# A change to a kernel

A Trainium2 kernel in raw Bass. Each change is traced through the code before it is run; then its result is given, and at the end why.

## The inputs

From the reference program:

~~~python
kernel_name = 'mk_dlrm_tower_d1_rec_r8_291c66'
~~~

The reference program's inputs, by name, type and shape:

~~~text
dense_ctx: float32 [512, 16]
ids: int32 [512, 39]
tbl_0: float32 [12500, 16]
tbl_1: float32 [12500, 16]
tbl_2: float32 [1000, 16]
tbl_3: float32 [1250, 16]
tbl_4: float32 [12500, 16]
tbl_5: float32 [125000, 16]
tbl_6: float32 [1000, 16]
tbl_7: float32 [1250, 16]
tbl_8: float32 [1250, 16]
tbl_9: float32 [1000, 16]
tbl_10: float32 [1250, 16]
tbl_11: float32 [1000, 16]
tbl_12: float32 [12500, 16]
tbl_13: float32 [12500, 16]
tbl_14: float32 [12500, 16]
tbl_15: float32 [1250, 16]
tbl_16: float32 [1000, 16]
tbl_17: float32 [12500, 16]
tbl_18: float32 [1000, 16]
tbl_19: float32 [125000, 16]
tbl_20: float32 [12500, 16]
tbl_21: float32 [1250, 16]
tbl_22: float32 [12500, 16]
tbl_23: float32 [125000, 16]
tbl_24: float32 [125000, 16]
tbl_25: float32 [1250, 16]
tbl_26: float32 [1000, 16]
tbl_27: float32 [1250, 16]
tbl_28: float32 [1000, 16]
tbl_29: float32 [1250, 16]
tbl_30: float32 [125000, 16]
tbl_31: float32 [1250, 16]
tbl_32: float32 [12500, 16]
tbl_33: float32 [125000, 16]
tbl_34: float32 [1000, 16]
tbl_35: float32 [1250, 16]
tbl_36: float32 [125000, 16]
tbl_37: float32 [12500, 16]
tbl_38: float32 [12500, 16]
W_top1: float32 [272, 512]
b_top1: float32 [512]
W_top2: float32 [512, 256]
b_top2: float32 [256]
W_top3: float32 [256, 1]
L0_rec_w0: float32 [39, 39, 128]
L0_rec_w1: float32 [39, 64, 128]
L0_rec_w2: float32 [39, 64, 128]
L0_rec_b0: float32 [128]
L0_rec_b1: float32 [128]
L0_rec_b2: float32 [128]
~~~

## The kernel

This version passes the check below. Lines that stand in the diff are not repeated here, as marked.

~~~python
from contextlib import ExitStack
import numpy as np
import concourse.bass as bass
from concourse import mybir
P = 128
B = 512
F = 39
D = 16
S = 128
HALF = S // 2
DENSE = 16
H1, H2 = 512, 256
NBT = B // P
DC = 4
QPB = D // DC
N = DC * P
# ... lines 17 to 23 stand in the diff
R0_LAST = (len(DELTAS) - (T0 - 1) * DPT) * F
T1 = -(-F // 2)
# ... lines 26 to 35 stand in the diff
L2S = [("L2", g) for g in range(G1)]
# ... lines 37 to 43 stand in the diff
F32 = mybir.dt.float32
# ... lines 45 to 79 stand in the diff
    for t in (2 * g, 2 * g + 1):
        if t < last:
            out.append((t, end if t == last - 1 else full))
    return out
def tower_kernel(nc, ids, tbls, sel, ident, w0a, w0b, w1, w2, biases, wt1, bt1, wt2, bt2, wt3, ctxT, out):
    with ExitStack() as ctx:
        def sb(name, shape, dt=F32):
            return ctx.enter_context(nc.sbuf_tensor(name, shape, dt))
        def psum(name, shape, dt=F32):
            return ctx.enter_context(nc.psum_tensor(name, shape, dt))
        def sem(name):
# ... lines 91 to 97 stand in the diff
        w1_sb = sb("w1_sb", [P, T1, S])
        w2_sb = sb("w2_sb", [P, T1, S])
        high_w = {k: sb(f"high_w_{k}", [P, len(SPLIT[k]), 2, S], F32R) for k in SPLIT}
        low_w = {k: sb(f"low_w_{k}", [P, len(SPLIT[k]), 2, S], F32R) for k in SPLIT}
# ... lines 102 to 120 stand in the diff
        bt1_sb = sb("bt1_sb", [P, H1 // P])
        wt2_sb = sb("wt2_sb", [P, H1 // P, H2])
# ... lines 123 to 137 stand in the diff
        sel_in = sem("sel_in")
        w0_in = sem("w0_in")
        w1_in = sem("w1_in")
        w2_in = sem("w2_in")
        bias_in = sem("bias_in")
        top_in = sem("top_in")
        tile_in = [sem(f"tile_in{t}") for t in range(NBT)]
        gathered = sem("gathered")
        zeroed = sem("zeroed")
        edge_zeroed = sem("edge_zeroed")
        w0_folded = sem("w0_folded")
        high_w_ready = sem("high_w_ready")
        low_w_ready = sem("low_w_ready")
        part0_ready = sem("part0_ready")
        rest_ready = sem("rest_ready")
        part1_ready = sem("part1_ready")
        split = sem("split")
        transposed = sem("transposed")
        xT_ready = sem("xT_ready")
        base_done = sem("base_done")
# ... lines 158 to 175 stand in the diff
        h2_ready = sem("h2_ready")
        y_done = sem("y_done")
        y_ready = sem("y_ready")
        out_written = sem("out_written")
        block = ctx.enter_context(nc.Block())
# ... lines 181 to 196 stand in the diff
                sp.dma_start(w_sb[:, 0:T1 - 1, :],
                             w[0:full1, :].rearrange("(t p) s -> p t s", p=P)).then_inc(s, 16)
                sp.dma_start(w_sb[0:R1_LAST, T1 - 1, :], w[full1:, :]).then_inc(s, 16)
            sp.dma_start(wt1_sb[:, :, :], wt1[0:2 * P, :].rearrange("(t p) n -> p t n", p=P)).then_inc(top_in, 16)
            sp.dma_start(wt1c_sb[:, :], wt1[2 * P:, :]).then_inc(top_in, 16)
            sp.dma_start(bt1_sb[:, :], bt1).then_inc(top_in, 16)
            sp.dma_start(wt2_sb[:, :, :], wt2.rearrange("(t p) n -> p t n", p=P)).then_inc(top_in, 16)
            sp.dma_start(bt2_sb[:, :], bt2).then_inc(top_in, 16)
            sp.dma_start(wt3_sb[:, :], wt3).then_inc(top_in, 16)
            sp.dma_start(ctx_sb[:, :], ctxT).then_inc(top_in, 16)
# ... lines 207 to 218 stand in the diff
                    src = x0_dram[bass.ds(i, 1), bass.ds(2 * t + half, many, 2), :].rearrange("a f n -> (a f) n")
                    sp.dma_start(spread[half * HALF:(half + 1) * HALF, t:t + many, :],
                                 src.unsqueeze(0).to_broadcast([HALF, many, N])).then_inc(spread_in[p], 16)
            store_x0(0)
            sp.wait_ge(edge_zeroed, 1)
            for p in range(PIECES):
                spread_piece(0, p)
            store_x0(1)
            with sp.Fori(1, NCH - 1) as i:
                for p in range(PIECES):
                    spread_piece(i, p)
                store_x0(i + 1)
            for p in range(PIECES):
                spread_piece(NCH - 1, p)
            sp.wait_ge(y_ready, 1)
            sp.dma_start(out.rearrange("b o -> o b"), y_sb[:, :]).then_inc(out_written, 16)
# ... lines 235 to 253 stand in the diff
                for n, g in enumerate(SPLIT[kind]):
                    for j, (t, rows) in enumerate(tiles(kind, g)):
                        last = act.activation(high_w[kind][0:rows, n, j, :], w[0:rows, t, :], ACT.Copy)
# ... lines 257 to 270 stand in the diff
                    act.wait_ge(transposed, i)
                act.activation(parts[:, :, 0, :], x0_of(i), ACT.Copy).then_inc(part0_ready, 1)
            def take_part1(i):
# ... lines 274 to 283 stand in the diff
                act.activation(high[0:rows, split_slot(i, kind, g), 0:k, :],
                               prod[0:rows, slot(i, kind, g), 0:k, :], ACT.Copy).then_inc(high_ready, 1)
            def relu0(i):
# ... lines 287 to 293 stand in the diff
                               bias=bias_sb[0:HALF, 0:1]).then_inc(x1_ready, 1)
                act.activation(r01[HALF:S, :], z0[HALF:S, :], ACT.Relu,
                               bias=bias_sb[HALF:S, 0:1]).then_inc(r01_ready, 1)
            def relu1(i):
                act.wait_ge(mm_done, number(i, "L1", G1 - 1))
                if known(i, 1):
                    act.wait_ge(prod_done, number(i, "L2", G1 - 1))
                act.activation(x2[0:HALF, :], z1[HALF:S, :], ACT.Relu,
                               bias=bias_sb[HALF:S, 1:2]).then_inc(x2_ready, 1)
                act.activation(x2[HALF:S, :], z1[HALF:S, :], ACT.Relu,
                               bias=bias_sb[HALF:S, 1:2]).then_inc(x2_ready, 1)
                act.activation(r01[0:HALF, :], z1[0:HALF, :], ACT.Relu,
# ... lines 306 to 311 stand in the diff
                    take_high(i, "L0", g)
                    if g == 1 and not first:
                        relu1(i - 1)
                if first:
                    relu0(i)
                else:
                    for g in range(G1):
# ... lines 319 to 339 stand in the diff
            split_weights("L1", w1_sb)
            act.wait_ge(w2_in, 32)
            split_weights("L2", w2_sb)
# ... lines 343 to 349 stand in the diff
                one_pass(i)
            one_pass(NCH - 1, last=True)
            relu1(NCH - 1)
            for g in range(G1):
                take_high(NCH, "L2", g)
            relu2(NCH - 1)
# ... lines 356 to 369 stand in the diff
                dve.wait_ge(part0_ready, i + 1)
                dve.tensor_tensor(rest[:, :, :], x0_of(i), parts[:, :, 0, :], ALU.subtract).then_inc(rest_ready, 1)
            def take_part2(i):
                dve.wait_ge(part1_ready, i + 1)
                dve.tensor_tensor(parts[:, :, 2, :], rest[:, :, :], parts[:, :, 1, :],
# ... lines 375 to 403 stand in the diff
                    dve.wait_ge(x1_ready, 2 * (i + 1))
                if g % PIECE == 0:
                    dve.wait_ge(spread_in[g // PIECE], 32 * (i + 1))
                free_slot(i, "L1", g)
                dve.tensor_tensor(prod[:, slot(i, "L1", g), :, :], spread[:, 2 * g:2 * g + 2, :],
                                  x1[:, :].unsqueeze(1).to_broadcast([P, 2, N]),
                                  ALU.mult).then_inc(prod_done, 1)
            def product2(i, g):
                if g == 0:
                    dve.wait_ge(x2_ready, 2 * (i + 1))
                free_slot(i + 1, "L2", g)
# ... lines 415 to 428 stand in the diff
                    if first and (kind, g) == L1S[0]:
                        for x in L0S[-LAG:]:
                            take_low(i, *x)
                    if n >= LAG and not (first and order[n - LAG] in L0S[-LAG:]):
                        take_low(i, *order[n - LAG])
                    if kind == "L0":
                        product0(i, g)
                    elif kind == "L2":
# ... lines 437 to 450 stand in the diff
                    for j, (t, rows) in enumerate(tiles(kind, g)):
# ... lines 452 to 460 stand in the diff
                                  ).then_inc(w0_folded, 1)
            split_weights("L0", w0_sb, 1)
            split_weights("L1", w1_sb, 2)
            split_weights("L2", w2_sb, 3)
            take_rest(0)
            take_part2(0)
            one_pass(0, first=True)
            with dve.Fori(1, NCH - 1) as i:
                one_pass(i)
            one_pass(NCH - 1, last=True)
            for g in range(G1 + LAG):
                if g >= LAG:
# ... lines 473 to 514 stand in the diff
                    if kind == "L0":
                        pe.wait_ge(r01_ready, 2 * i - 1)
                    elif kind == "L1":
# ... lines 518 to 563 stand in the diff
            with pe.Fori(1, NCH - 1) as i:
                one_pass(i)
            one_pass(NCH - 1, last=True)
# ... lines 567 to 575 stand in the diff
                pe.matmul(o, wt1_sb[:, 1, cols], logit2[:, :], start=False, stop=True).then_inc(h1_done, 1)
            for m in range(H2 // P):
# ... lines 578 to 601 stand in the diff
    from concourse.bass_utils import run_bass_kernel_spmd
    a = {k: np.asarray(v) for k, v in inputs.items()}
    bf16 = ml_dtypes.bfloat16
# ... lines 605 to 611 stand in the diff
        "ids": a["ids"],
# ... lines 613 to 619 stand in the diff
        "wt1": np.concatenate([wt1[HALF:S], wt1[:HALF], wt1[S:]], axis=0),
        "bt1": a["b_top1"].reshape(-1, P).T,
        "wt2": a["W_top2"],
        "bt2": a["b_top2"].reshape(-1, P).T,
        "wt3": a["W_top3"].reshape(-1, P).T,
        "ctxT": a["dense_ctx"].T,
    }
    for f in range(F):
        arrays[f"tbl_{f}"] = a[f"tbl_{f}"]
    arrays = {f"{k}_dram": np.ascontiguousarray(v) for k, v in arrays.items()}
    nc = bacc.Bacc("TRN2", target_bir_lowering=False, num_devices=1)
    ap = {k: nc.dram_tensor(k, v.shape, mybir.dt.from_np(v.dtype), kind="ExternalInput").ap()
          for k, v in arrays.items()}
    out = nc.dram_tensor("out_dram", (B, 1), F32, kind="ExternalOutput").ap()
    tower_kernel(nc, ap["ids_dram"], [ap[f"tbl_{f}_dram"] for f in range(F)],
                 *[ap[f"{k}_dram"] for k in ("sel", "ident", "w0a", "w0b", "w1", "w2", "biases",
                                             "wt1", "bt1", "wt2", "bt2", "wt3", "ctxT")], out)
    r = run_bass_kernel_spmd(nc, [arrays], core_ids=[0])
    return r.results[0]["out_dram"]
~~~

## The check

Each version is built for the chip and then run in the instruction-level simulator with its race detector on. The run must end, and the outputs must be finite and agree with the reference within bounds. A version can fail by a data race, a semaphore race, a deadlock, NaN or inf, wrong values, a read of memory that it has not written, or a refusal by the build. The simulator fills memory that was never written with NaN and refuses most reads of bytes that still belong to an earlier tile.

## Change 1, to the kernel above

~~~diff
--- before.py
+++ after.py
@@ -17,7 +17,7 @@
 NCH = NBT * QPB
 PARTS = 3
 SR = PARTS * F
-DELTAS = list(range(1, (F + 1) // 2)) + [0]
+DELTAS = list(range((F + 1) // 2))
 DPT = P // F
 T0 = -(-len(DELTAS) // DPT)
 R0 = DPT * F
@@ -26,10 +26,8 @@
 R1_LAST = (F - (T1 - 1) * 2) * HALF
 G0 = T0 // 2 + T0 % 2
 G1 = T1 // 2
-NSEL = 1 + T0
 RING = 4
-HRING = 2
-BC = 2
+HRING = 3
 LAG = 2
 L0S = [("L0", g) for g in range(G0)]
 L1S = [("L1", g) for g in range(G1)]
@@ -37,7 +35,10 @@
 FIRST, EVERY = L0S + L1S, L0S + L2S + L1S
 PIECE = 2
 PIECES = G1 // PIECE
-SPLIT = {"L0": (0, 3), "L2": (2, 5, 8), "L1": (1, 4, 7)}
+DVE_LOW = {"L0": (1,), "L2": (2, 7), "L1": (2, 7)}
+POOL_LOW = {"L0": (0, 3), "L2": (0, 4, 6, 9), "L1": (1, 4, 5, 6)}
+SPLIT = {k: tuple(sorted(DVE_LOW[k] + POOL_LOW[k])) for k in POOL_LOW}
+GATHERS = {1: range(0, 3), 2: range(3, 7), 3: range(7, 11)}
 ALU = mybir.AluOpType
 ACT = mybir.ActivationFunctionType
 AX = mybir.AxisListType
@@ -45,35 +46,33 @@
 F32R = mybir.dt.float32r
 BF16 = mybir.dt.bfloat16
 I32 = mybir.dt.int32
-def is_split(kind, g):
-    return g in SPLIT[kind]
 def known(i, least):
     return not isinstance(i, int) or i >= least
-def number(i, kind, g, split_only=False):
-    def count(groups):
-        return sum(1 for x in groups if is_split(*x) or not split_only)
+def all_of(i):
+    return FIRST if isinstance(i, int) and i == 0 else L2S if isinstance(i, int) and i == NCH else EVERY
+def among(groups, which):
+    return [(k, g) for k, g in groups if which is None or g in which[k]]
+def number(i, kind, g, which=None):
+    at = among(all_of(i), which).index((kind, g)) + 1
     if isinstance(i, int) and i == 0:
-        return count(FIRST[:FIRST.index((kind, g)) + 1])
-    order = L2S if isinstance(i, int) and i == NCH else EVERY
-    return (i - 1) * count(EVERY) + count(FIRST) + count(order[:order.index((kind, g)) + 1])
-def before(i, kind, g, back, split_only=False):
-    def some(groups):
-        return [x for x in groups if is_split(*x) or not split_only]
-    order = FIRST if isinstance(i, int) and i == 0 else L2S if isinstance(i, int) and i == NCH else EVERY
-    at = some(order).index((kind, g)) - back
+        return at
+    return (i - 1) * len(among(EVERY, which)) + len(among(FIRST, which)) + at
+def before(i, kind, g, back, which=None):
+    order = among(all_of(i), which)
+    at = order.index((kind, g)) - back
     if at >= 0:
-        return (i, *some(order)[at])
+        return (i, *order[at])
     if not known(i, 1):
         return None
-    assert some(FIRST)[at] == some(EVERY)[at]
-    return (i - 1, *some(EVERY)[at])
+    assert among(FIRST, which)[at] == among(EVERY, which)[at]
+    return (i - 1, *among(EVERY, which)[at])
 def slot(i, kind, g):
     return (number(i if isinstance(i, int) else 1, kind, g) - 1) % RING
 def split_slot(i, kind, g):
-    return (number(i if isinstance(i, int) else 1, kind, g, True) - 1) % HRING
-assert len(EVERY) % RING == 0 and G0 % BC == 0 and T1 % 2 == 0 and G1 % PIECE == 0
-assert sum(is_split(*x) for x in EVERY) % HRING == 0
-assert not any(is_split(*x) for x in EVERY[-LAG:])
+    return (number(i if isinstance(i, int) else 1, kind, g, SPLIT) - 1) % HRING
+assert len(EVERY) % RING == 0 and T1 % 2 == 0 and G1 % PIECE == 0
+assert len(among(EVERY, SPLIT)) % HRING == 0
+assert not among(EVERY[-LAG:], DVE_LOW)
 def tiles(kind, g):
     out = []
     last, full, end = (T0, R0, R0_LAST) if kind == "L0" else (T1, P, R1_LAST)
@@ -91,7 +90,7 @@
             return ctx.enter_context(nc.semaphore(name))
         ids_sb = sb("ids_sb", [P, NBT, F], I32)
         emb = sb("emb", [P, NBT, F, D])
-        sel_sb = sb("sel_sb", [SR, NSEL, P], BF16)
+        sel_sb = sb("sel_sb", [SR, R0], BF16)
         ident_sb = sb("ident_sb", [P, P], BF16)
         w0_sb = sb("w0_sb", [R0, T0, S])
         w0m_sb = sb("w0m_sb", [R0, T0, S])
@@ -102,19 +101,19 @@
         bias_sb = sb("bias_sb", [S, 3])
         rest = sb("rest", [P, DC, F])
         parts = sb("parts", [P, DC, PARTS, F], BF16)
-        xT = sb("xT", [SR, 2, N], BF16)
-        x0rep = sb("x0rep", [R0, N])
+        xT = sb("xT", [SR, N], BF16)
+        x0rows = sb("x0rows", [2 * F, N])
+        spread0 = sb("spread0", [P, 2 * G0, N])
         spread = sb("spread", [P, T1, N])
-        x0_dram = nc.dram_tensor("x0_rows", [NCH, F, N], F32, kind="Internal")
-        x1 = sb("x1", [P, N])
-        x2 = sb("x2", [P, N])
+        x0_dram = nc.dram_tensor("x0_rows", [NCH, 2 * F, N], F32, kind="Internal")
         prod = sb("prod", [P, RING, 2, N])
         high = sb("high", [P, HRING, 2, N], F32R)
         low = sb("low", [P, HRING, 2, N], F32R)
         r01 = sb("r01", [P, N])
         r2 = sb("r2", [P, N])
-        acc01 = sb("acc01", [P, NBT, N])
-        acc2 = sb("acc2", [P, NBT, N])
+        fold = sb("fold", [P, N // 2])
+        logit01 = sb("logit01", [P, B])
+        logit2 = sb("logit2", [P, B])
         ctx_sb = sb("ctx_sb", [DENSE, B])
         wt1_sb = sb("wt1_sb", [P, 2, H1])
         wt1c_sb = sb("wt1c_sb", [DENSE, H1])
@@ -123,15 +122,15 @@
         bt2_sb = sb("bt2_sb", [P, H2 // P])
         wt3_sb = sb("wt3_sb", [P, H2 // P])
         y_sb = sb("y_sb", [1, B])
-        logit01, logit2 = spread[:, 0, :], spread[:, 1, :]
-        h1 = spread[:, 2:2 + H1 // P, :]
-        h2 = spread[:, 2 + H1 // P:2 + H1 // P + H2 // P, :]
-        bc = psum("bc", [P, BC, 2, N])
+        h1 = spread[:, 0:H1 // P, :]
+        h2 = spread[:, H1 // P:H1 // P + H2 // P, :]
+        base = psum("base", [P, N])
+        x1 = psum("x1", [P, N])
+        x2 = psum("x2", [P, N])
         z0 = psum("z0", [P, N])
         z1 = psum("z1", [P, N])
         z2 = psum("z2", [P, N])
-        aux = psum("aux", [P, N])
-        auxT = aux[:, :].bitcast(BF16)
+        turned = psum("turned", [P, N], BF16)
         def x0_of(i):
             return emb[:, bass.ds(i // QPB, 1), :, bass.ds((i % QPB) * DC, DC)].rearrange("p a f d -> p (a d) f")
         ids_in = sem("ids_in")
@@ -158,18 +157,18 @@
         x0_ready = sem("x0_ready")
         x0_stored = sem("x0_stored")
         spread_in = [sem(f"spread_in{p}") for p in range(PIECES)]
-        spread_done = sem("spread_done")
+        spread0_in = sem("spread0_in")
         prod_done = sem("prod_done")
         high_ready = sem("high_ready")
-        low_ready = sem("low_ready")
+        dve_low = sem("dve_low")
+        pool_low = sem("pool_low")
         mm_done = sem("mm_done")
         x1_ready = sem("x1_ready")
         x2_ready = sem("x2_ready")
         r01_ready = sem("r01_ready")
         r2_ready = sem("r2_ready")
-        r01_added = sem("r01_added")
-        r2_added = sem("r2_added")
-        logits_ready = sem("logits_ready")
+        r01_free = sem("r01_free")
+        r2_free = sem("r2_free")
         h1_done = sem("h1_done")
         h1_ready = sem("h1_ready")
         h2_done = sem("h2_done")
@@ -181,16 +180,17 @@
         @block.sync
         def _(sp):
             sp.dma_start(ids_sb[:, :, :], ids.rearrange("(t p) f -> p t f", p=P)).then_inc(ids_in, 16)
-            sp.dma_start(sel_sb[:, :, :], sel).then_inc(sel_in, 16)
+            sp.dma_start(sel_sb[:, :], sel).then_inc(sel_in, 16)
             sp.dma_start(ident_sb[:, :], ident).then_inc(sel_in, 16)
             full0 = (T0 - 1) * R0
+            sp.wait_ge(zeroed, 1)
             sp.dma_start(w0_sb[:, 0:T0 - 1, :],
                          w0a[0:full0, :].rearrange("(t p) s -> p t s", p=R0)).then_inc(w0_in, 16)
             sp.dma_start(w0_sb[0:R0_LAST, T0 - 1, :], w0a[full0:, :]).then_inc(w0_in, 16)
-            sp.dma_start(w0m_sb[:, 0:T0 - 1, :],
-                         w0b[0:full0, :].rearrange("(t p) s -> p t s", p=R0)).then_inc(w0_in, 16)
-            sp.wait_ge(zeroed, 1)
-            sp.dma_start(w0m_sb[0:R0_LAST - F, T0 - 1, :], w0b[full0:, :]).then_inc(w0_in, 16)
+            sp.dma_start(w0m_sb[F:R0, 0, :], w0b[0:R0 - F, :]).then_inc(w0_in, 16)
+            sp.dma_start(w0m_sb[:, 1:T0 - 1, :],
+                         w0b[R0 - F:full0 - F, :].rearrange("(t p) s -> p t s", p=R0)).then_inc(w0_in, 16)
+            sp.dma_start(w0m_sb[0:R0_LAST, T0 - 1, :], w0b[full0 - F:, :]).then_inc(w0_in, 16)
             sp.dma_start(bias_sb[:, :], biases).then_inc(bias_in, 16)
             full1 = (T1 - 1) * P
             for w, w_sb, s in ((w1, w1_sb, w1_in), (w2, w2_sb, w2_in)):
@@ -207,12 +207,19 @@
             def store_x0(i):
                 sp.wait_ge(x0_ready, i + 1)
                 sp.dma_start(x0_dram[bass.ds(i, 1), :, :].rearrange("a f n -> (a f) n"),
-                             x0rep[0:F, :]).then_inc(x0_stored, 16)
+                             x0rows[:, :]).then_inc(x0_stored, 16)
+                sp.wait_ge(x0_stored, 16 * (i + 1))
+                if known(i, 1):
+                    sp.wait_ge(prod_done, number(i - 1, "L0", G0 - 1))
+                for j in range(DPT):
+                    many = len(range(j, len(DELTAS), DPT))
+                    row = x0_dram[bass.ds(i, 1), j:j + F, :].rearrange("a f n -> (a f) n")
+                    src = bass.AP(row.tensor, row.offset, [[N, F], [DPT * N, many], [1, N]],
+                                  runtime_checks=row.runtime_checks)
+                    sp.dma_start(spread0[j * F:(j + 1) * F, 0:many, :], src).then_inc(spread0_in, 16)
             def spread_piece(i, p):
                 if known(i, 1):
                     sp.wait_ge(prod_done, number(i, "L2", PIECE * (p + 1) - 1))
-                if p == 0:
-                    sp.wait_ge(x0_stored, 16 * (i + 1))
                 for half in range(2):
                     t = 2 * PIECE * p
                     many = len(range(2 * t + half, min(F, 2 * t + 4 * PIECE), 2))
@@ -235,19 +242,74 @@
             sp.wait_ge(out_written, 16)
         @block.gpsimd
         def _(pool):
-            pool.memset(w0m_sb[:, T0 - 1, :], 0.0).then_inc(zeroed, 1)
+            pool.memset(w0m_sb[:, 0, :], 0.0).then_inc(zeroed, 1)
             pool.wait_ge(zeroed, 1)
             pool.memset(spread[HALF:P, T1 - 1, :], 0.0).then_inc(edge_zeroed, 1)
             pool.wait_ge(edge_zeroed, 1)
             pool.wait_ge(ids_in, 16)
-            for t in range(NBT):
-                for f in range(F):
-                    pool.indirect_dma_start(
-                        out=emb[:, t, f, :], out_offset=None, in_=tbls[f],
-                        in_offset=bass.IndirectOffsetOnAxis(ap=ids_sb[:, t, f:f + 1], axis=0),
-                    ).then_inc(tile_in[t], 16)
+            def gather(t, f):
+                pool.indirect_dma_start(
+                    out=emb[:, t, f, :], out_offset=None, in_=tbls[f],
+                    in_offset=bass.IndirectOffsetOnAxis(ap=ids_sb[:, t, f:f + 1], axis=0),
+                ).then_inc(tile_in[t], 16)
+            def tell_gathered(t):
                 pool.wait_ge(tile_in[t], 16 * F)
                 pool.sem_inc(gathered, 1)
+            def take_low(i, kind, g):
+                if g not in POOL_LOW[kind]:
+                    return
+                pool.wait_ge(high_ready, number(i, kind, g, SPLIT))
+                old = before(i, kind, g, HRING, SPLIT)
+                if old:
+                    pool.wait_ge(mm_done, number(*old))
+                k, rows = len(tiles(kind, g)), tiles(kind, g)[0][1]
+                h = split_slot(i, kind, g)
+                pool.tensor_tensor(low[0:rows, h, 0:k, :], prod[0:rows, slot(i, kind, g), 0:k, :],
+                                   high[0:rows, h, 0:k, :].bitcast(F32), ALU.subtract).then_inc(pool_low, 1)
+            def add(i, r, logit, free):
+                half, sample = N // 2, logit[:, bass.ds((i // QPB) * P, P)]
+                pool.tensor_tensor(fold[:, :], r[:, 0:half], r[:, half:N], ALU.add)
+                pool.tensor_tensor(fold[:, 0:P], fold[:, 0:P], fold[:, P:half], ALU.add)
+                pool.tensor_tensor(sample, sample, fold[:, 0:P], ALU.add).then_inc(free, 1)
+            def add01(i):
+                pool.wait_ge(r01_ready, 2 * (i + 1))
+                add(i, r01, logit01, r01_free)
+            def add2(i):
+                pool.wait_ge(r2_ready, i + 1)
+                add(i, r2, logit2, r2_free)
+            def one_pass(i, first=False):
+                share = [t for t in GATHERS if isinstance(i, int) and i in GATHERS[t]]
+                todo = []
+                for t in share:
+                    n, m = i - GATHERS[t][0], len(GATHERS[t])
+                    todo = [(t, f) for f in range(F * n // m, F * (n + 1) // m)]
+                for t in GATHERS:
+                    if isinstance(i, int) and i == GATHERS[t][-1] + 1:
+                        tell_gathered(t)
+                for kind, g in all_of(i):
+                    take_low(i, kind, g)
+                    if todo:
+                        gather(*todo.pop(0))
+                    if (kind, g) == ("L0", 2) and not first:
+                        add01(i - 1)
+                    if (kind, g) == ("L1", 4) and not first:
+                        add2(i - 1)
+                assert not todo
+            pool.memset(logit01[:, :], 0.0).then_inc(r01_free, 1)
+            pool.memset(logit2[:, :], 0.0).then_inc(r2_free, 1)
+            for f in range(F):
+                gather(0, f)
+            tell_gathered(0)
+            one_pass(0, first=True)
+            ends = GATHERS[NBT - 1][-1] + 2
+            for i in range(1, ends):
+                one_pass(i)
+            with pool.Fori(ends, NCH) as i:
+                one_pass(i)
+            for g in range(G1):
+                take_low(NCH, "L2", g)
+            add01(NCH - 1)
+            add2(NCH - 1)
         @block.scalar
         def _(act):
             def split_weights(kind, w):
@@ -257,14 +319,12 @@
                 last.then_inc(high_w_ready, 1)
             def take_xT(i):
                 act.wait_ge(transposed, i + 1)
-                act.activation(xT[:, bass.ds(i % 2, 1), :].rearrange("p a n -> p (a n)"), auxT[0:SR, 0:N],
-                               ACT.Copy).then_inc(xT_ready, 1)
-            def take_base(i):
+                act.activation(xT[:, :], turned[0:SR, :], ACT.Copy).then_inc(xT_ready, 1)
+            def take_rows(i):
                 act.wait_ge(base_done, i + 1)
                 if known(i, 1):
-                    act.wait_ge(prod_done, number(i - 1, "L0", G0 - 1))
                     act.wait_ge(x0_stored, 16 * i)
-                act.activation(x0rep[:, :], aux[0:R0, :], ACT.Copy).then_inc(x0_ready, 1)
+                act.activation(x0rows[:, :], base[0:2 * F, :], ACT.Copy).then_inc(x0_ready, 1)
             def take_part0(i):
                 act.wait_ge(gathered, (i // QPB) + 1)
                 if known(i, 1):
@@ -274,10 +334,10 @@
                 act.wait_ge(rest_ready, i + 1)
                 act.activation(parts[:, :, 1, :], rest[:, :, :], ACT.Copy).then_inc(part1_ready, 1)
             def take_high(i, kind, g):
-                if not is_split(kind, g):
+                if g not in SPLIT[kind]:
                     return
                 act.wait_ge(prod_done, number(i, kind, g))
-                old = before(i, kind, g, HRING, True)
+                old = before(i, kind, g, HRING, SPLIT)
                 if old:
                     act.wait_ge(mm_done, number(*old))
                 k, rows = len(tiles(kind, g)), tiles(kind, g)[0][1]
@@ -287,7 +347,7 @@
                 act.wait_ge(mm_done, number(i, "L0", G0 - 1))
                 if known(i, 1):
                     act.wait_ge(prod_done, number(i - 1, "L1", G1 - 1))
-                    act.wait_ge(r01_added, i)
+                    act.wait_ge(r01_free, i + 1)
                 act.activation(x1[0:HALF, :], z0[0:HALF, :], ACT.Relu,
                                bias=bias_sb[0:HALF, 0:1]).then_inc(x1_ready, 1)
                 act.activation(x1[HALF:S, :], z0[0:HALF, :], ACT.Relu,
@@ -306,6 +366,7 @@
                                bias=bias_sb[0:HALF, 1:2]).then_inc(r01_ready, 1)
             def relu2(i):
                 act.wait_ge(mm_done, number(i + 1, "L2", G1 - 1))
+                act.wait_ge(r2_free, i + 1)
                 act.activation(r2[:, :], z2[:, :], ACT.Relu, bias=bias_sb[:, 2:3]).then_inc(r2_ready, 1)
             def one_pass(i, first=False, last=False):
                 for g in range(G0):
@@ -319,21 +380,27 @@
                         take_high(i, "L2", g)
                         if g == 2:
                             relu0(i)
-                        if g == 4 and not last:
+                        if last:
+                            continue
+                        if g == 0:
                             take_part0(i + 1)
-                        if g == 6 and not last:
+                        if g == 3:
                             take_part1(i + 1)
+                        if g == 6:
+                            take_xT(i + 1)
+                        if g == 9:
+                            take_rows(i + 1)
+                if first:
+                    take_part0(i + 1)
+                    take_part1(i + 1)
                 for g in range(G1):
-                    if first and g == 0:
-                        take_part0(i + 1)
-                        take_part1(i + 1)
                     take_high(i, "L1", g)
-                    if g == 2 and not first:
+                    if first and g == 3:
+                        take_xT(i + 1)
+                    if first and g == 6:
+                        take_rows(i + 1)
+                    if not first and g == 2:
                         relu2(i - 1)
-                    if g == 4 and not last:
-                        take_xT(i + 1)
-                    if g == 6 and not last:
-                        take_base(i + 1)
             act.wait_ge(w0_folded, T0)
             split_weights("L0", w0_sb)
             act.wait_ge(w1_in, 32)
@@ -343,7 +410,7 @@
             take_part0(0)
             take_part1(0)
             take_xT(0)
-            take_base(0)
+            take_rows(0)
             act.wait_ge(bias_in, 16)
             one_pass(0, first=True)
             with act.Fori(1, NCH - 1) as i:
@@ -356,14 +423,14 @@
             act.wait_ge(top_in, 16 * 7)
             for m in range(H1 // P):
                 act.wait_ge(h1_done, m + 1)
-                act.activation(h1[:, m, :], bc[:, m // 2, m % 2, :], ACT.Relu,
+                act.activation(h1[:, m, :], (z0, z1, z2, x1)[m][:, :], ACT.Relu,
                                bias=bt1_sb[:, m:m + 1]).then_inc(h1_ready, 1)
             for m in range(H2 // P):
                 act.wait_ge(h2_done, m + 1)
-                act.activation(h2[:, m, :], (z0, z1)[m][:, :], ACT.Relu,
+                act.activation(h2[:, m, :], (x2, base)[m][:, :], ACT.Relu,
                                bias=bt2_sb[:, m:m + 1]).then_inc(h2_ready, 1)
             act.wait_ge(y_done, 1)
-            act.activation(y_sb[:, :], z2[0:1, :], ACT.Copy).then_inc(y_ready, 1)
+            act.activation(y_sb[:, :], z0[0:1, :], ACT.Copy).then_inc(y_ready, 1)
         @block.vector
         def _(dve):
             def take_rest(i):
@@ -375,29 +442,33 @@
                                   ALU.subtract).then_inc(split, 1)
             def free_slot(i, kind, g):
                 old = before(i, kind, g, RING)
-                if old and is_split(*old[1:]):
-                    dve.wait_ge(low_ready, number(*old, True))
-                elif old:
-                    dve.wait_ge(mm_done, number(*old))
+                if old:
+                    _, k, at = old
+                    if at in DVE_LOW[k]:
+                        dve.wait_ge(dve_low, number(*old, DVE_LOW))
+                    elif at in POOL_LOW[k]:
+                        dve.wait_ge(pool_low, number(*old, POOL_LOW))
+                    else:
+                        dve.wait_ge(mm_done, number(*old))
             def take_low(i, kind, g):
-                if not is_split(kind, g):
+                if g not in DVE_LOW[kind]:
                     return
-                dve.wait_ge(high_ready, number(i, kind, g, True))
-                old = before(i, kind, g, HRING, True)
+                dve.wait_ge(high_ready, number(i, kind, g, SPLIT))
+                old = before(i, kind, g, HRING, SPLIT)
                 if old:
                     dve.wait_ge(mm_done, number(*old))
                 k, rows = len(tiles(kind, g)), tiles(kind, g)[0][1]
                 h = split_slot(i, kind, g)
                 dve.tensor_tensor(low[0:rows, h, 0:k, :], prod[0:rows, slot(i, kind, g), 0:k, :],
-                                  high[0:rows, h, 0:k, :].bitcast(F32), ALU.subtract).then_inc(low_ready, 1)
+                                  high[0:rows, h, 0:k, :].bitcast(F32), ALU.subtract).then_inc(dve_low, 1)
             def product0(i, g):
-                dve.wait_ge(spread_done, i * G0 + g + 1)
                 if g == 0:
                     dve.wait_ge(x0_ready, i + 1)
+                    dve.wait_ge(spread0_in, 16 * DPT * (i + 1))
                 free_slot(i, "L0", g)
                 k, rows = len(tiles("L0", g)), tiles("L0", g)[0][1]
-                dve.tensor_tensor(prod[0:rows, slot(i, "L0", g), 0:k, :], bc[0:rows, g % BC, 0:k, :],
-                                  x0rep[0:rows, :].unsqueeze(1).to_broadcast([rows, k, N]),
+                dve.tensor_tensor(prod[0:rows, slot(i, "L0", g), 0:k, :], spread0[0:rows, 2 * g:2 * g + k, :],
+                                  base[0:rows, :].unsqueeze(1).to_broadcast([rows, k, N]),
                                   ALU.mult).then_inc(prod_done, 1)
             def product1(i, g):
                 if g == 0:
@@ -415,14 +486,6 @@
                 dve.tensor_tensor(prod[:, slot(i + 1, "L2", g), :, :], spread[:, 2 * g:2 * g + 2, :],
                                   x2[:, :].unsqueeze(1).to_broadcast([P, 2, N]),
                                   ALU.mult).then_inc(prod_done, 1)
-            def add01(i):
-                dve.wait_ge(r01_ready, 2 * (i + 1))
-                a = acc01[:, bass.ds(i // QPB, 1), :].rearrange("p a n -> p (a n)")
-                dve.tensor_tensor(a, a, r01[:, :], ALU.add).then_inc(r01_added, 1)
-            def add2(i):
-                dve.wait_ge(r2_ready, i + 1)
-                a = acc2[:, bass.ds(i // QPB, 1), :].rearrange("p a n -> p (a n)")
-                dve.tensor_tensor(a, a, r2[:, :], ALU.add).then_inc(r2_added, 1)
             def one_pass(i, first=False, last=False):
                 order = FIRST if first else EVERY
                 for n, (kind, g) in enumerate(order):
@@ -437,14 +500,10 @@
                         product2(i - 1, g)
                     else:
                         product1(i, g)
-                    if (kind, g) == ("L2", 1):
-                        add01(i - 1)
-                    if (kind, g) == (("L1", 0) if first else ("L2", 4)) and not last:
+                    if (kind, g) == (("L1", 0) if first else ("L2", 1)) and not last:
                         take_rest(i + 1)
-                    if (kind, g) == (("L1", 1) if first else ("L2", 7)) and not last:
+                    if (kind, g) == (("L1", 1) if first else ("L2", 4)) and not last:
                         take_part2(i + 1)
-                    if (kind, g) == ("L1", 6) and not first:
-                        add2(i - 1)
             def split_weights(kind, w, done):
                 dve.wait_ge(high_w_ready, done)
                 for n, g in enumerate(SPLIT[kind]):
@@ -452,9 +511,7 @@
                         last = dve.tensor_tensor(low_w[kind][0:rows, n, j, :], w[0:rows, t, :],
                                                  high_w[kind][0:rows, n, j, :].bitcast(F32), ALU.subtract)
                 last.then_inc(low_w_ready, 1)
-            dve.memset(acc01[:, :, :], 0.0)
-            dve.memset(acc2[:, :, :], 0.0)
-            dve.wait_ge(w0_in, 16 * 4)
+            dve.wait_ge(w0_in, 16 * 5)
             for t in range(T0):
                 r = R0_LAST if t == T0 - 1 else R0
                 dve.tensor_tensor(w0_sb[0:r, t, :], w0_sb[0:r, t, :], w0m_sb[0:r, t, :], ALU.add
@@ -473,42 +530,22 @@
                     take_low(NCH, "L2", g - LAG)
                 if g < G1:
                     product2(NCH - 1, g)
-                if g == 1:
-                    add01(NCH - 1)
-            dve.wait_ge(r01_added, NCH)
-            dve.tensor_reduce(logit01.rearrange("p (t b) -> p t b", b=P),
-                              acc01[:, :, :].rearrange("p t (d b) -> p t b d", d=DC), AX.X, ALU.add
-                              ).then_inc(logits_ready, 1)
-            add2(NCH - 1)
-            dve.wait_ge(r2_added, NCH)
-            dve.tensor_reduce(logit2.rearrange("p (t b) -> p t b", b=P),
-                              acc2[:, :, :].rearrange("p t (d b) -> p t b d", d=DC), AX.X, ALU.add
-                              ).then_inc(logits_ready, 1)
         @block.tensor
         def _(pe):
             def turn(i):
                 pe.wait_ge(split, i + 1)
                 if known(i, 1):
-                    pe.wait_ge(x0_ready, i)
+                    pe.wait_ge(xT_ready, i)
                 for d in range(DC):
-                    last = pe.transpose(auxT[0:SR, d * P:(d + 1) * P],
+                    last = pe.transpose(turned[0:SR, d * P:(d + 1) * P],
                                         parts[:, d, :, :].rearrange("p a f -> p (a f)"), ident_sb[:, :])
                 last.then_inc(transposed, 1)
-            def chosen(i, m, rows, dst):
-                return pe.matmul(dst, sel_sb[:, m, 0:rows],
-                                 xT[:, bass.ds(i % 2, 1), :].rearrange("p a n -> p (a n)"), start=True, stop=True)
-            def base(i):
+            def make_base(i):
                 pe.wait_ge(xT_ready, i + 1)
-                chosen(i, 0, R0, aux[0:R0, :]).then_inc(base_done, 1)
-            def spread_rows(i, g):
-                if g < BC:
-                    if known(i, 1):
-                        pe.wait_ge(prod_done, number(i - 1, "L0", G0 - BC + g))
-                else:
-                    pe.wait_ge(prod_done, number(i, "L0", g - BC))
-                for j, (t, rows) in enumerate(tiles("L0", g)):
-                    last = chosen(i, 1 + t, rows, bc[0:rows, g % BC, j, :])
-                last.then_inc(spread_done, 1)
+                if known(i, 1):
+                    pe.wait_ge(x0_ready, i)
+                    pe.wait_ge(prod_done, number(i - 1, "L0", G0 - 1))
+                pe.matmul(base[0:R0, :], sel_sb[:, :], xT[:, :], start=True, stop=True).then_inc(base_done, 1)
             def sum_group(i, kind, g):
                 z, w = {"L0": (z0, w0_sb), "L1": (z1, w1_sb), "L2": (z2, w2_sb)}[kind]
                 if g == 0 and known(i, 1):
@@ -518,46 +555,45 @@
                         pe.wait_ge(r01_ready, 2 * i)
                 count = T0 if kind == "L0" else T1
                 rows_of = tiles(kind, g)
-                if not is_split(kind, g):
+                if g not in SPLIT[kind]:
                     pe.wait_ge(prod_done, number(i, kind, g))
                     for j, (t, rows) in enumerate(rows_of):
                         last = pe.matmul(z[:, :], w[0:rows, t, :], prod[0:rows, slot(i, kind, g), j, :],
                                          start=(t == 0), stop=(t == count - 1))
                 else:
                     n, h = SPLIT[kind].index(g), split_slot(i, kind, g)
-                    pe.wait_ge(high_ready, number(i, kind, g, True))
+                    pe.wait_ge(high_ready, number(i, kind, g, SPLIT))
                     for j, (t, rows) in enumerate(rows_of):
                         for v in (high_w, low_w):
                             pe.matmul(z[:, :], v[kind][0:rows, n, j, :], high[0:rows, h, j, :],
                                       start=(t == 0 and v is high_w), stop=False)
-                    pe.wait_ge(low_ready, number(i, kind, g, True))
+                    if g in DVE_LOW[kind]:
+                        pe.wait_ge(dve_low, number(i, kind, g, DVE_LOW))
+                    else:
+                        pe.wait_ge(pool_low, number(i, kind, g, POOL_LOW))
                     for j, (t, rows) in enumerate(rows_of):
                         last = pe.matmul(z[:, :], high_w[kind][0:rows, n, j, :], low[0:rows, h, j, :],
                                          start=False, stop=(t == count - 1))
                 last.then_inc(mm_done, 1)
             def one_pass(i, first=False, last=False):
                 for g in range(G0):
-                    if g + BC < G0:
-                        spread_rows(i, g + BC)
                     sum_group(i, "L0", g)
                 if not first:
                     for g in range(G1):
                         sum_group(i, "L2", g)
+                        if g == 3 and not last:
+                            turn(i + 1)
+                        if g == 6 and not last:
+                            make_base(i + 1)
                 for g in range(G1):
                     sum_group(i, "L1", g)
-                    if last:
-                        continue
-                    if g == 1:
+                    if first and g == 1:
                         turn(i + 1)
-                    if g == 3:
-                        base(i + 1)
-                    if g in (4, 5):
-                        spread_rows(i + 1, g - 4)
+                    if first and g == 3:
+                        make_base(i + 1)
             pe.wait_ge(sel_in, 32)
             turn(0)
-            base(0)
-            for g in range(BC):
-                spread_rows(0, g)
+            make_base(0)
             pe.wait_ge(w0_folded, T0)
             pe.wait_ge(low_w_ready, 3)
             one_pass(0, first=True)
@@ -567,9 +603,10 @@
             for g in range(G1):
                 sum_group(NCH, "L2", g)
             pe.wait_ge(top_in, 16 * 7)
-            pe.wait_ge(logits_ready, 2)
+            pe.wait_ge(r01_free, NCH + 1)
+            pe.wait_ge(r2_free, NCH + 1)
             for m in range(H1 // P):
-                o = bc[:, m // 2, m % 2, :]
+                o = (z0, z1, z2, x1)[m][:, :]
                 cols = slice(m * P, (m + 1) * P)
                 pe.matmul(o, wt1c_sb[:, cols], ctx_sb[:, :], start=True, stop=False)
                 pe.matmul(o, wt1_sb[:, 0, cols], logit01[:, :], start=False, stop=False)
@@ -578,24 +615,16 @@
                 for k in range(H1 // P):
                     if m == 0:
                         pe.wait_ge(h1_ready, k + 1)
-                    last = pe.matmul((z0, z1)[m][:, :], wt2_sb[:, k, m * P:(m + 1) * P], h1[:, k, :],
+                    last = pe.matmul((x2, base)[m][:, :], wt2_sb[:, k, m * P:(m + 1) * P], h1[:, k, :],
                                      start=(k == 0), stop=(k == H1 // P - 1))
                 last.then_inc(h2_done, 1)
             for k in range(H2 // P):
                 pe.wait_ge(h2_ready, k + 1)
-                last = pe.matmul(z2[0:1, :], wt3_sb[:, k:k + 1], h2[:, k, :],
+                last = pe.matmul(z0[0:1, :], wt3_sb[:, k:k + 1], h2[:, k, :],
                                  start=(k == 0), stop=(k == H2 // P - 1))
             last.then_inc(y_done, 1)
 def selection(bf16):
-    take = np.zeros((NSEL, P), np.int64)
-    take[0, :] = np.arange(P) % F
-    for t in range(T0):
-        for j in range(DPT):
-            n = t * DPT + j
-            if n < len(DELTAS):
-                take[1 + t, j * F:(j + 1) * F] = (np.arange(F) + DELTAS[n]) % F
-    rows = np.arange(SR) % F
-    return (rows[:, None, None] == take[None, :, :]).astype(bf16)
+    return (np.arange(SR)[:, None] % F == np.arange(R0)[None, :] % F).astype(bf16)
 def kernel(**inputs):
     import ml_dtypes
     import concourse.bacc as bacc
@@ -605,7 +634,6 @@
     fields = np.arange(F)
     h_of = np.concatenate([fields for _ in DELTAS])
     k_of = np.concatenate([(fields + d) % F for d in DELTAS])
-    mirrored = (len(DELTAS) - 1) * F
     swap = np.concatenate([np.arange(HALF, S), np.arange(HALF)])
     wt1 = a["W_top1"]
     arrays = {
@@ -613,7 +641,7 @@
         "sel": selection(bf16),
         "ident": np.eye(P).astype(bf16),
         "w0a": a["L0_rec_w0"][h_of, k_of],
-        "w0b": a["L0_rec_w0"][k_of, h_of][:mirrored],
+        "w0b": a["L0_rec_w0"][k_of, h_of][F:],
         "w1": a["L0_rec_w1"].reshape(F * HALF, S)[:, swap],
         "w2": a["L0_rec_w2"].reshape(F * HALF, S),
         "biases": np.stack([a["L0_rec_b0"], a["L0_rec_b1"][swap], a["L0_rec_b2"]], axis=1),
~~~

### Trace

1. Hunks in order:
- Constants: `DELTAS = range(20)`, so T0=7, R0=117, R0_LAST=78, G0=4, G1=10, NCH=16. HRING=3. SPLIT is divided into DVE_LOW and POOL_LOW; GATHERS is new.
- Numbering helpers take a `which` filter.
- SBUF: `sel_sb`, single `xT`, `x0rows`, `spread0`, `fold`, `logit01/2`. PSUM: `base`, `x1`, `x2`, `turned` replace `bc`, `aux`.
- Semaphores: `spread0_in`, `dve_low`, `pool_low`, `r01_free`, `r2_free`.
- SP: w0/w0m loads, store plus three `spread0` loads.
- Pool: spread-out gathers, lows, logit sums.
- ACT, DVE, PE: moved steps, new waits. Top layers use other banks. Host: `sel`, `w0b`.

2. Numbering. SPLIT is L0 (0,1,3), L2 (0,2,4,6,7,9), L1 (1,2,4,5,6,7): 15 per EVERY, 9 in FIRST, both multiples of 3. EVERY has 24 groups, FIRST 14; 24 % 4 = 0, so a register pass using pass 1's slots is right. The last two groups, L1 8 and 9, are not in DVE_LOW. The asserts hold, and the tails of FIRST and EVERY agree for 3 or 4 back.

3. Space. SBUF per partition: tables, ids and embeddings 11,098; w0/w0m 7,168; w1/w2 20,480; high_w/low_w 15×2,048=30,720; spread0 16,384; spread 40,960; prod 16,384; high and low 24,576; the rest about 28,000. That is about 196,000 of roughly 212,992 bytes. PSUM: six 2 KiB tensors plus 1 KiB `turned`, seven banks.

4. w0m. `w0b` has 19·39=741 rows. Loads take rows 0–78, 78–663 (5·117) and 663–741 (78 rows). Is the memset of tile 0 ordered before the load at F:R0? `sp.wait_ge(zeroed, 1)` now stands before it. Five DMAs give 80, which `dve.wait_ge(w0_in, 16 * 5)` asks for. The 39 zero rows are delta 0, the unmirrored diagonal.

5. spread0. The source pattern `[[N, F], [DPT * N, many], [1, N]]` from row j gives row j+f+3t. many is 7, 7, 6; the largest row is 38+19=57, inside 78. `base` row r is x0[r % 39] by `selection`, so partition j·39+f, tile t, holds field (f+delta) % 39, matching `k_of`. Tile 6 uses j=0,1, 78 rows, as R0_LAST says; unwritten parts are not read. Store to load is ordered by `sp.wait_ge(x0_stored, 16 * (i + 1))`, which also covers `spread_piece`, issued later on SP. Reuse is held by `prod_done` of (i-1, L0, 3). Counts 48(i+1) cannot mix chunks, because that wait precedes the next loads.

6. base, turned, xT. `make_base(i)` waits for xT, for ACT's row copy (`x0_ready, i`) and for DVE's last product0. DVE reads `base` only after `x0_ready, i + 1`, which ACT raises on completing its read, so the two readers do not collide. `turn(i)` waits `xT_ready, i`. Can single-buffered `xT` be overwritten while base(i-1) reads it? ACT already waited `base_done` for i-1 in `take_rows`; closed. `x0rows` waits `x0_stored, 16 * i`.

7. x1, x2 in PSUM. DVE's products have one SBUF and one PSUM input, legal. ACT rewrites x1 after `prod_done` (i-1, L1, 9) and x2 after (i, L2, 9). Pool's lows and sums touch only prod, high, low, r01, r2, fold and logits, all SBUF.

8. Low halves. In pass 0 Pool takes L0 0,3 and L1 1,4,5,6; `pool_low` is raised in that order, and PE and `free_slot` index it with POOL_LOW. Ring reuse in pass i: L0 0..3 replace L1 6,7,8,9, waiting pool_low, dve_low, mm_done, mm_done. `low` and `high` slots wait `mm_done` three splits back, and that matmul itself waited for the low.

9. Deadlock. Pool at (L0,2) waits for relu1(i-1), which ACT reaches at L0 g=1 after PE ends L1 of i-1; Pool's lows for that pass are already issued. relu0(i) waits `r01_free` i+1: one from the memset, i from adds. DVE at (L2,4) waits part1, ACT's g=3, after relu0, which needs L0 3's low from Pool after add01; nothing there needs DVE beyond L0. PE turns after L2 3, base after L2 6; ACT xT at g=6, rows at g=9. No cycle. First pass: ACT parts before L1, DVE at L1 0 and 1, PE after L1 1 and 3; consistent.

10. Gathers. 13 fields per pass for tile 1 (14 groups in pass 0), about 10 for the others. Tile 1 is told at pass 3, tile 2 at 7, tile 3 at 11, exactly where ACT calls `take_part0` for 4, 8, 12. Fori starts at 12. All counted.

11. Pool `add`: three instructions in a row, `fold` written, then read and rewritten, then read, with no wait. Is that a race? The Trainium skill's GPSIMD page says a core serves the same partitions of every instruction and starts the next after its own share; the hazard is reading partitions another core wrote. Here every operand keeps partitions 0–127, so each core reads what it wrote. On the printed facts it is ordered, though DVE here does wait on its own semaphores, and the detector's treatment of Pool is not shown. The logit memsets rest on the same order.

12. Sums: 512 columns fold to 256 then 128, summing d; four chunks add into each 128-sample slice. Final `r01_free`, `r2_free` reach 17 = NCH+1.

13. Top layers. z0, z1, z2, x1 have been read: the free counts cover ACT, and PE's product waits cover x1. x2 and base likewise. h1/h2 in `spread` are written after all products. z0 is reused after `h1_ready`. Closed.

14. Starts and stops: L0 0 and L2 0 are split; start falls on the first high matmul at t=0. L0 3 and L2 9 end with stop on the low matmul at t=6 and 19.

15. No certain fault was found. The riskiest access is `fold` on Pool, closed by the per-core order over unchanged partitions; should the detector want semaphores there, a data race would come first. The forecast is a pass.

Verdict before the run: it passes the check (chance of passing: 71 in 100).

### Result

The version failed with a data race.

~~~text
RaceCondition: Single-core race (core 0)
READ(fold) without proper synchronization with prior op WRITE(fold) which is Pool instruction #72, but this READ is only synchronized with Pool instructions through #64.
Prior Instruction I-414 :  PL TensorTensor wait:S[r01_ready]>=2 out=[dt.float32@fold_set:[[256, 128], [1, 256]]] in=[dt.float32@r01_set:[[512, 128], [1, 256]], dt.float32@r01_set+256:[[512, 128], [1, 256]]] op=AluOpType.add 
Current Instruction I-415 :  PL TensorTensor out=[dt.float32@fold_set:[[256, 128], [1, 128]]] in=[dt.float32@fold_set:[[256, 128], [1, 128]], dt.float32@fold_set+128:[[256, 128], [1, 128]]] op=AluOpType.add 
~~~

## Trying a fix

Step 11 names the place but takes Pool's program order as enough. I-414 is the first `tensor_tensor` of `add(0, r01, ...)`: it waits `r01_ready` >= 2, writes `fold` and is Pool instruction #72. I-415, the second, reads columns 0-127 and 128-255 of `fold`, while Pool is synchronized only through #64. The change's new `add` puts neither an increment nor a wait between them. The third instruction repeats the slip, the next `add` rewrites `fold` without awaiting the last read, and each `sample` is read back without awaiting its memset or earlier sum. A repair needs completion increments and Pool waits at all these places. Waits inside `add` cover every caller and keep the sums on Pool.

~~~diff
--- before.py
+++ after.py
@@ -170,4 +170,5 @@
         r01_free = sem("r01_free")
         r2_free = sem("r2_free")
+        folded = sem("folded")
         h1_done = sem("h1_done")
         h1_ready = sem("h1_ready")
@@ -267,15 +268,21 @@
                 pool.tensor_tensor(low[0:rows, h, 0:k, :], prod[0:rows, slot(i, kind, g), 0:k, :],
                                    high[0:rows, h, 0:k, :].bitcast(F32), ALU.subtract).then_inc(pool_low, 1)
-            def add(i, r, logit, free):
+            def add(i, r, logit, free, n):
                 half, sample = N // 2, logit[:, bass.ds((i // QPB) * P, P)]
-                pool.tensor_tensor(fold[:, :], r[:, 0:half], r[:, half:N], ALU.add)
-                pool.tensor_tensor(fold[:, 0:P], fold[:, 0:P], fold[:, P:half], ALU.add)
+                pool.tensor_tensor(fold[:, :], r[:, 0:half], r[:, half:N], ALU.add).then_inc(folded, 1)
+                pool.wait_ge(folded, n + 1)
+                pool.tensor_tensor(fold[:, 0:P], fold[:, 0:P], fold[:, P:half], ALU.add).then_inc(folded, 1)
+                pool.wait_ge(folded, n + 2)
                 pool.tensor_tensor(sample, sample, fold[:, 0:P], ALU.add).then_inc(free, 1)
             def add01(i):
                 pool.wait_ge(r01_ready, 2 * (i + 1))
-                add(i, r01, logit01, r01_free)
+                pool.wait_ge(r01_free, i + 1)
+                pool.wait_ge(r2_free, i + 1)
+                add(i, r01, logit01, r01_free, 4 * i)
             def add2(i):
                 pool.wait_ge(r2_ready, i + 1)
-                add(i, r2, logit2, r2_free)
+                pool.wait_ge(r01_free, i + 2)
+                pool.wait_ge(r2_free, i + 1)
+                add(i, r2, logit2, r2_free, 4 * i + 2)
             def one_pass(i, first=False):
                 share = [t for t in GATHERS if isinstance(i, int) and i in GATHERS[t]]
~~~

Each chunk raises `folded` four times, so bases `4 * i` and `4 * i + 2` match the alternating `add01(i)`, `add2(i)`. The free counts include the memsets: `r01_free` is i+1 before `add01(i)` and i+2 after it, and `r2_free` is i+1 before `add2(i)`. Every new wait is for earlier Pool work, so no cycle appears. One semaphore and no memory are added. The main risk is a second fault in the register passes, which the early stop hid. Chance of passing: 85 in 100.

The patched version passed the check.

The pass confirms that the patch cures the race; nothing ran on a chip. "Pool waits at all these places" is too wide. `r01_ready` and `r2_ready` already bring in memsets, earlier sums and each last `fold` read, through those accesses' own or later Pool increments, except for `fold` at `add2(NCH - 1)` after `add01(NCH - 1)`. So the try's statement that each `sample` is read back without awaiting its memset or earlier sum was false. There `pool.wait_ge(r01_free, i + 2)` adds needed order; the other free waits repeat existing order. No hunk ran alone. The sums stay on Pool.

## Why change 1 failed

The deciding rule comes from the message: for the race detector, issue order on Pool does not order a read after a write. Before the change each sum was a single DVE add with no `fold` between, and `relu0` awaited `r01_added` before the next one.

For a chip, the Trainium skill's GPSIMD page names the hazard as reading partitions that a different core wrote. Here all operands start at partition 0 and span 128, so each core reads its own. Harm is not shown, and the patch is shown to mend only what the check reports.

The trace in hindsight. Step 11 reached the exact place, asked "Is that a race?" and closed it with "On the printed facts it is ordered". It took the GPSIMD page's cross-core hazard as the whole rule for the check, which includes a race detector. In the printed Pool code `pool.memset(w0m_sb[:, 0, :], 0.0).then_inc(zeroed, 1)` is followed by Pool's own `pool.wait_ge(zeroed, 1)`, but ahead of a memset of another tensor. The step even noted that DVE waits on its own semaphores, and step 15 named this race as the alternative, yet forecast a pass.

Step 11's "The logit memsets rest on the same order" is also wrong: Pool's later `pool_low` increments feed the matmuls, ACT's relu and `r01_ready`, so the memsets are covered by waits.

Step 9's "nothing there needs DVE beyond L0" is too wide. Before `relu0`, ACT's `take_high(i, "L2", 2)` waits for DVE's product of that group, and `take_part1` waits for `rest_ready`, which DVE raises after (L2,1). DVE issues both before it waits at (L2,4), so the finding of no cycle stands.

The trace missed a second exposure: at the end `add2(NCH - 1)` rewrites `fold` right after `add01(NCH - 1)` reads it. `relu2` waits only for `r2_free` and for `mm_done`, which rests on Pool lows issued before that `add01`. That pair likely would be reported too; no run tried it alone. In the patched version `add2` waits for `r01_free` at i + 2, which orders it.

To carry over. When a change chains Pool instructions through one scratch buffer, look for a wait between each write and the next read, and between each read and the next rewrite. The wait must rest on the completion of the earlier access. It may be direct or come through another engine's semaphore. The same partitions on the same core do not satisfy this race detector.
